# A change to a kernel

A Trainium2 kernel in raw Bass. Each change is traced through the code before it is run; then its result is given, and at the end why.

## The inputs

From the reference program:

~~~python
kernel_name = 'mk_perceiver_d1_seqx_r2_522e7c'
~~~

The reference program's inputs, by name, type and shape:

~~~text
x: float32 [1, 256, 512]
ctx_1024: float32 [1, 25088, 512]
L0_xattn_Wq: float32 [512, 512]
L0_xattn_Wk: float32 [512, 512]
L0_xattn_Wv: float32 [512, 512]
L0_xattn_gq: float32 [32]
L0_xattn_bq: float32 [32]
L0_xattn_gk: float32 [32]
L0_xattn_bk: float32 [32]
L0_xattn_Wp: float32 [512, 512]
L0_xattn_bp: float32 [512]
L0_attn_qkv_w: float32 [512, 1536]
L0_attn_qkv_b: float32 [1536]
L0_attn_out_w: float32 [512, 512]
L0_attn_out_b: float32 [512]
L0_ffn_ln_g: float32 [512]
L0_ffn_ln_b: float32 [512]
L0_ffn_router_w: float32 [512, 8]
L0_ffn_up_W: float32 [8, 512, 2048]
L0_ffn_up_b: float32 [8, 2048]
L0_ffn_down_W: float32 [8, 2048, 512]
L0_ffn_down_b: float32 [8, 512]
L0_ffn_spec0_W: float32 [2, 2048, 2048]
L0_ffn_spec0_b: float32 [2, 2048]
L0_ffn_ln0_g: float32 [2, 2048]
L0_ffn_ln0_b: float32 [2, 2048]
L0_ffn_spec1a_W: float32 [2, 2048, 1024]
L0_ffn_spec1a_b: float32 [2, 1024]
L0_ffn_spec1b_W: float32 [2, 1024, 2048]
L0_ffn_spec1b_b: float32 [2, 2048]
L0_ffn_ln1_g: float32 [2, 2048]
L0_ffn_ln1_b: float32 [2, 2048]
L0_ffn_spec2_W: float32 [2, 2048, 2048]
L0_ffn_spec2_b: float32 [2, 2048]
~~~

## The kernel

This version passes the check below. Parts that the changes do not touch are left out, as marked.

~~~python
from contextlib import ExitStack
import concourse.bass as bass
from concourse import mybir
TOK, C, H, D = 256, 512, 16, 32
NK = 25088
P = 128
TT, CT = TOK // P, C // P
KT = NK // P
HG = P // D
NG = H // HG
# ... lines 11 to 16 stand in the diff
LAYERS = [
    ("up0", "gelu", 4, "xn", "h1", 0),
    ("up1", "gelu", 4, "xn", "h2", 1),
    ("spec0", "norm", 16, "h1", "pre", 0),
    ("spec1a", "gelu", 16, "h2", "h1", 1),
    ("spec1b", "norm", 8, "h1", "pre", 1),
    ("down0", "down", 16, "h2", "y", 0),
    ("up2", "gelu", 4, "xn", "h1", 2),
    ("spec2", "gelu", 16, "h1", "h2", 2),
    ("down2", "down", 16, "h2", "y", 2),
    ("up3", "gelu", 4, "xn", "h2", 3),
# ... lines 28 to 36 left out
LAST_READER = {"up0": ("down1", 1), "up1": ("down3", 1), "spec1a": ("spec0", 0), "norm spec0": ("spec1a", 0),
               "up2": ("spec1b", 0), "spec2": ("down0", 0), "norm spec1b": ("spec2", 0), "up3": ("down2", 0)}
# ... lines 39 to 53 left out
CHUNK_BASE, FILL_BASE, EARLY_BASE, STAGE_BASE = {}, {}, {}, {}
# ... lines 55 to 62 left out
SOURCE = {"spec0": "up0", "spec1a": "up1", "spec1b": "spec1a", "spec2": "up2",
          "down0": "spec0", "down1": "spec1b", "down2": "spec2", "down3": "up3"}
COLS, BIAS_COLS = {}, 0
# ... lines 66 to 72 left out
def perceiver_block(nc, a, out, NKT=KT):
    f32, f32r = mybir.dt.float32, mybir.dt.float32r
    ALU, ACT, AX = mybir.AluOpType, mybir.ActivationFunctionType, mybir.AxisListType.X
    nq = (NKT - 4) // UNROLL
    life = ExitStack()
    with life:
        def sb(name, shape, dt=f32, scope=life):
            return scope.enter_context(nc.sbuf_tensor(name, shape, dt))
        def ps(name, shape, scope):
            return scope.enter_context(nc.psum_tensor(name, shape, f32))
# ... lines 83 to 85 left out
        def once(name):
            if name not in named:
                named[name] = sem(name)
            return named[name]
# ... lines 90 to 104 left out
        for i in range(WR):
            if i == WR // 2:
                late_slots = ExitStack()
                qkv_w = sb("qkv_w", [P, CT, 3 * C], f32, late_slots)
                wp = sb("wp", [P, CT, C], f32, late_slots)
# ... lines 110 to 114 left out
        xn = sb("x_norm", [P, TT, C])
        ident = sb("ident", [P, P])
        neg_half = sb("neg_half", [P, 1])
        stat = sb("stat", [P, 4, 32])
        row_stat = sb("row_stat", [P, TT, 6])
        row_mean = sb("row_mean", [P, TT, 2])
# ... lines 121 to 124 left out
        rows = sb("bias_rows", [P, 5, C], f32, early)
        out_w = sb("out_w", [P, CT, C], f32, early)
        lnv = sb("ln_rows", [P, 2, C], f32, early)
        attn = ExitStack()
        raw = [sb(f"ctx_raw{i}", [P, CT, P], f32, attn) for i in range(4)]
        ctx_hi = [sb(f"ctx_hi{i}", [P, CT, P], f32r, attn) for i in range(2)]
        ctx_lo = [sb(f"ctx_lo{i}", [P, CT, P], f32r, attn) for i in range(2)]
        wk_hi = sb("wk_hi", [P, CT, C], f32r, attn)
        wk_lo = sb("wk_lo", [P, CT, C], f32r, attn)
        wv_hi = sb("wv_hi", [P, CT, C], f32r, attn)
        wv_lo = sb("wv_lo", [P, CT, C], f32r, attn)
        q_hi = sb("q_hi", [P, NG, TOK], f32r, attn)
        q_lo = sb("q_lo", [P, NG, TOK], f32r, attn)
        k_c = sb("k_centred", [P, H, D], f32, attn)
        k_sq = sb("k_sq", [P, H, D], f32, attn)
        k_var = sb("k_var", [P, 3, H], f32, attn)
        k_eps = sb("k_eps", [P, 1], f32, attn)
        k_n = sb("k_n", [P, H, D], f32, attn)
        kt_hi = [sb(f"kt_hi{i}", [P, NG, P], f32r, attn) for i in range(2)]
        kt_lo = [sb(f"kt_lo{i}", [P, NG, P], f32r, attn) for i in range(2)]
        v_sb = [sb(f"v_sb{i}", [P, C], f32, attn) for i in range(4)]
        probs = [early_probs, [sb(f"odd_probs{i}", [P, HG, 2, TOK], f32, attn) for i in range(2)]]
        zeros = probs[1][1][:, 0].rearrange("p j t -> p (j t)")
        psum_a = ExitStack()
        o_ps = ps("o_ps", [P, NG, TOK], psum_a)
        kv_ps = ps("kv_ps", [P, 2, C], psum_a)
        s_ps = ps("s_ps", [P, HG, 2, TOK], psum_a)
# ... lines 152 to 173 stand in the diff
        pre = sb("pre", [P, FT, TOK], f32, ffn)
        stage = [sb(f"stage{i}", [P, TOK], f32, ffn) for i in range(4)]
        sq = [sb(f"sq{i}", [P, 4, TOK], f32, ffn) for i in range(2)]
        sq_total = sb("sq_total", [P, 4, TOK], f32, ffn)
        hid["xn"] = (sb("xn_hi", [P, CT, TOK], f32r, ffn), sb("xn_lo", [P, CT, TOK], f32r, ffn))
        gate_t = sb("gate_t", [E, TOK], f32, ffn)
        mean_w = sb("mean_w", [P, P], f32, ffn)
# ... lines 181 to 186 left out
        y_ps = ps("y_ps", [P, TT, C], psum_f)
        f_ps = ps("f_ps", [P, 4, 512], psum_f)
        m_ps = ps("m_ps", [P, 2, 512], psum_f)
# ... lines 190 to 193 left out
        nx_t, nx = pre[:, 0:CT], as_rows(pre[:, 8:12])
        q_turned_in = s_ps[:, 0:2].rearrange("p a b t -> p (a b) t")
        k_dram = [nc.dram_tensor(f"k_dram{i}", (P, HG, C // HG), f32).ap() for i in range(2)]
# ... lines 197 to 207 left out
        s_made, probs_made, av_made = sem("s_made"), sem("probs_made"), sem("av_made")
# ... lines 209 to 221 left out
        def wait(eng, s, v):
            if not isinstance(v, int) or v > 0:
                eng.wait_ge(s, v)
# ... lines 225 to 238 left out
        def per_row(ap2, n):
            return ap2.unsqueeze(2).to_broadcast([ap2.shape[0], ap2.shape[1], n])
        def repeat(ap2, n):
            return ap2.unsqueeze(1).to_broadcast([ap2.shape[0], n, ap2.shape[1]])
# ... lines 243 to 262 left out
        def _(sp):
            for name, dst in (("x", x), ("wq", wq), ("wk", wk), ("wv", wv), ("head_vecs", head_vecs)):
                sp.dma_start(dst[:], a[name]).then_inc(once(name + "_in"), 16)
            def load_ctx(it, r):
                wait(sp, ctx_lo_made, n_of(it, r, 1, -3))
# ... lines 268 to 275 left out
            for name, dst in (("bias_rows", rows), ("out_w", out_w), ("ln_rows", lnv),
                              ("router_w", router_w), ("down_b", down_b), ("bias_cols", vec)):
                sp.dma_start(dst[:], a[name]).then_inc(once(name + "_in"), 16)
            sp.wait_ge(once("q_parts_made"), 1)
            for name, dst in (("wp", wp), ("qkv_w", qkv_w)):
                sp.dma_start(dst[:], a[name]).then_inc(once(name + "_in"), 16)
            def put_keys(it, r):
                sp.wait_ge(k_blocked, n_of(it, r, 1, 1))
                for b in range(HG):
                    sp.dma_start(k_dram[r % 2][:, b].rearrange("(q d) n -> d q n", q=HG),
                                 k_blocks[r % 2][b * D:(b + 1) * D]).then_inc(k_put[r % 2], 16)
            def get_keys(it, r):
                sp.wait_ge(k_put[r % 2], moved(it, r, HG))
# ... lines 289 to 308 left out
        def _(pool):
            g = nc.gpsimd
            own, count = sem("pool_own"), [0]
            def link(ins):
                count[0] += 1
                ins.then_inc(own, 1)
                pool.wait_ge(own, count[0])
            def deviations(n, tag):
                pool.wait_ge(once(tag + "_var"), 1)
                g.tensor_tensor(stat[:, 2, 0:n], stat[:, 3, 0:n], neg_half[:].to_broadcast([P, n]),
                                ALU.pow).then_inc(once(tag + "_dev"), 1)
# ... lines 320 to 322 left out
            link(g.affine_select(out=ident[:], in_=ident[:], compare_op=ALU.not_equal, fill=1.0,
                                 base=0, pattern=[[-1, P]], channel_multiplier=1))
            c3 = centre[:].rearrange("p (b d) -> p b d", b=HG)
            link(g.memset(centre[:], -1.0 / D))
            link(g.affine_select(out=c3, in_=c3, compare_op=ALU.is_ge, fill=0.0, base=0,
                                 pattern=[[-D, HG], [0, D]], channel_multiplier=1))
            link(g.affine_select(out=c3, in_=c3, compare_op=ALU.is_ge, fill=0.0, base=D - 1,
                                 pattern=[[D, HG], [0, D]], channel_multiplier=-1))
            g.tensor_tensor(centre[:], centre[:], ident[:], ALU.add).then_inc(once("consts"), 1)
# ... lines 332 to 334 left out
            def low_part(it, r):
                pool.wait_ge(ctx_hi_made, n_of(it, r, 1, 1))
                wait(pool, v_made, n_of(it, r, 1, -1))
                g.tensor_tensor(ctx_lo[r % 2][:], raw[r % 4][:], ctx_hi[r % 2][:].bitcast(f32),
                                ALU.subtract).then_inc(ctx_lo_made, 1)
            def deviation(it, r):
                pool.wait_ge(k_sum_made, n_of(it, r, 1, 1))
                g.tensor_tensor(k_var[:, 1], k_var[:, 0], k_eps[:].to_broadcast([P, H]), ALU.add)\
                    .then_inc(k_var_made, 1)
                pool.wait_ge(k_var_made, n_of(it, r, 1, 1))
                wait(pool, k_normed, n_of(it, r))
                g.tensor_tensor(k_var[:, 2], k_var[:, 1], neg_half[:].to_broadcast([P, H]), ALU.pow)\
# ... lines 347 to 353 left out
            deviations(TT * H, "q")
            deviation(0, 0)
            step(0, 1)
            step(0, 2)
            step(0, 3)
            with pool.Fori(0, nq - 1) as it:
                for r in range(4, 8):
                    step(it, r)
            for r in range(4, 8):
                step(nq - 1, r, last=(r == 7))
# ... lines 364 to 386 stand in the diff
            def sigmoid(it, r, half):
                act.wait_ge(s_made, n_of(it, r, 2, half + 1))
                wait(act, av_made, n_of(it, r, 2, half - 1))
                s.activation(probs[r % 2][half][:], s_ps[:], ACT.Sigmoid).then_inc(probs_made, 1)
            def square(it, r):
                act.wait_ge(k_made, n_of(it, r, 1, 1))
                wait(act, k_sum_made, n_of(it, r))
                s.activation(k_sq[:].rearrange("p h d -> p (h d)"), kv_ps[:, 0], ACT.Square,
                             scale=float(D) ** -0.5).then_inc(k_sq_made, 1)
                wait(act, k_normed, n_of(it, r))
                s.activation(k_c[:].rearrange("p h d -> p (h d)"), kv_ps[:, 0], ACT.Copy)\
# ... lines 398 to 407 left out
            two_tiles(0, 2)
            with act.Fori(0, nq) as it:
                two_tiles(it, 4)
                two_tiles(it, 6)
            for half in range(2):
                sigmoid(nq, 2, half)
# ... lines 414 to 420 stand in the diff
                s.activation(w_hi[i][:], w_raw[i % RAW][:], ACT.Copy).then_inc(w_hi_made, 1)
# ... lines 422 to 430 stand in the diff
            def column(key, half, q, per_q, more):
                first, per = COLS[key]
                i = at(half, per, q, per_q, first + more)
                return vec[:, i:i + 1] if isinstance(i, int) else vec[:, bass.ds(i, 1)]
            def wait_free(half, writer):
                reader, back = LAST_READER[writer]
                if half >= back:
                    act.wait_ge(w_used, (half - back) * CHUNKS_HALF + CHUNK_BASE[reader] + CHUNKS[reader] + 4)
            def apply(half, norm, n):
                k0 = NORMS.index(norm)
                act.wait_ge(scaled, half * 8 + 4 * k0 + n // 4 + 1)
                act.wait_ge(h_made, half * TILES_HALF + STAGE_BASE[norm] + n + 1)
                if n == 0:
                    wait_free(half, "norm " + norm)
                targets = [stage[n % 4][:], hid[NORM_OUT[norm]][0][:, n]]
                for dst in targets[:1] if vector_high(norm, n) else targets:
                    ins = s.activation(dst, pre[:, n], ACT.Gelu if k0 == 0 else ACT.Identity,
# ... lines 448 to 450 left out
            def squares(half, norm):
                k0 = NORMS.index(norm)
# ... lines 453 to 457 left out
            for half in range(HALVES):
                for name, kind, kt, src, dst, e in LAYERS:
                    per = OUT_TILES[name] // CHUNKS[name]
                    if half == 0 and name == "spec0":
                        act.wait_ge(once("logits_less_max"), 1)
                        s.activation(rt[:, 1], rt[:, 0], ACT.Exp).then_inc(once("router_exp"), 1)
                    if kind == "gelu":
                        wait_free(half, name)
                    for q in quads(act, name, kt):
                        for i in range(4):
# ... lines 468 to 494 left out
                            step, norm = hook(name, q, i)
# ... lines 496 to 498 left out
        def _(dve):
            v = nc.vector
            own, count = sem("dve_own"), [0]
            def link(ins):
                count[0] += 1
                ins.then_inc(own, 1)
                dve.wait_ge(own, count[0])
                return ins
            def low(half, q, base, i):
                dve.wait_ge(w_hi_made, at(half, CHUNKS_HALF, q, 4, base + i + 1))
                v.tensor_tensor(w_lo[i][:], w_raw[i % RAW][:], w_hi[i][:].bitcast(f32), ALU.subtract)\
                    .then_inc(w_lo_made, 1)
            def row_stats(src, tag):
# ... lines 512 to 514 left out
                v.tensor_scalar(stat[:, 3, 0:TT], row_mean[:, :, 1], 1e-5, None, ALU.add)\
                    .then_inc(once(tag + "_var"), 1)
                dve.wait_ge(once(tag + "_dev"), 1)
            def layernorm_rows(dst, src, tag):
                row_stats(src, tag)
                for i in range(TT):
                    v.tensor_scalar(dst[:, i], src[:, i], row_mean[:, i, 0:1], stat[:, 2, i:i + 1],
                                    ALU.subtract, ALU.mult).then_inc(once(tag + "n_made"), 1)
            def layernorm(dst, src, cen, sqr, eps, tag, meanwhile):
# ... lines 524 to 527 left out
                dve.sem_inc(once(tag + "_read"), 1)
                link(v.tensor_tensor(sqr, cen, cen, ALU.mult))
                link(v.tensor_reduce(stat[:, 1, 0:n], sqr, AX, ALU.add))
                v.tensor_scalar(stat[:, 3, 0:n], stat[:, 1, 0:n], 1.0 / w, eps, ALU.mult, ALU.add)\
                    .then_inc(once(tag + "_var"), 1)
                meanwhile()
                dve.wait_ge(once(tag + "_dev"), 1)
                link(v.tensor_tensor(dst, cen, per_row(stat[:, 2, 0:n], w), ALU.mult))
            def high_part(it, r):
# ... lines 537 to 542 left out
                wait(dve, v_made, n_of(it, r, 1, -1))
                v.tensor_copy(ctx_hi[r % 2][:], raw[r % 4][:]).then_inc(ctx_hi_made, 1)
            def split_keys(it, r):
                dve.wait_ge(k_moved[r % 2], moved(it, r))
                wait(dve, s_made, n_of(it, r, 2, -2))
# ... lines 548 to 551 left out
                v.tensor_tensor(lo, rows_, hi.bitcast(f32), ALU.subtract).then_inc(kt_lo_made, 1)
            def copy_values(it, r):
                dve.wait_ge(v_made, n_of(it, r, 1, 1))
                wait(dve, av_made, n_of(it, r, 2, -4))
                v.tensor_copy(v_sb[r % 4][:], kv_ps[:, 1]).then_inc(v_copied, 1)
            def sum_squares(it, r):
                dve.wait_ge(k_sq_made, n_of(it, r, 1, 1))
                v.tensor_reduce(k_var[:, 0], k_sq[:], AX, ALU.add).then_inc(k_sum_made, 1)
            def normalise(it, r):
                dve.wait_ge(k_kept, n_of(it, r, 1, 1))
                dve.wait_ge(k_dev_made, n_of(it, r, 1, 1))
                wait(dve, k_blocked, n_of(it, r))
# ... lines 564 to 566 left out
                wait(dve, kt_lo_made, n_of(it, r, 1, -1))
                v.transpose(k_blocks[r % 2][:].rearrange("p q (g k) -> p q g k", g=NG),
                            k_n[:].rearrange("p (g q) d -> p q g d", g=NG)).then_inc(k_blocked, 1)
# ... lines 570 to 588 left out
            v.tensor_copy(x_t[:], o_ps[:]).then_inc(once("x_t_made"), 1)
# ... lines 590 to 594 left out
            dve.sem_inc(once("wk_split"), 1)
# ... lines 596 to 603 left out
            gq, bq, gk, bk = (repeat(head_vecs[:, i], TT * H) for i in range(4))
            link(v.tensor_tensor(qn, qn, gq, ALU.mult))
            link(v.tensor_tensor(qn, qn, bq, ALU.add))
            link(v.tensor_scalar(big[0][:], big[0][:], float(D) ** -0.5, None, ALU.mult))
            link(v.tensor_tensor(tmp, qn, bk, ALU.mult))
            link(v.tensor_reduce(stat[:, 0, 0:TT * H], tmp, AX, ALU.add))
            link(v.tensor_tensor(qn, qn, gk, ALU.mult))
            link(v.tensor_tensor(tmp[:, :, 0:D - 1], qn[:, :, 0:D - 1],
                                 qn[:, :, D - 1:D].to_broadcast([P, TT * H, D - 1]), ALU.subtract))
            v.tensor_copy(tmp[:, :, D - 1], stat[:, 0, 0:TT * H]).then_inc(once("q_rows_made"), 1)
            dve.wait_ge(once("q_turned"), 1)
            link(v.tensor_copy(q_hi[:], q_turned_in))
            v.tensor_tensor(q_lo[:], q_turned_in, q_hi[:].bitcast(f32), ALU.subtract)\
# ... lines 617 to 621 left out
            split_keys(0, 0)
            normalise(0, 1)
            copy_values(0, 1)
            two_tiles(0, 2)
            with dve.Fori(0, nq - 1) as it:
                two_tiles(it, 4)
                two_tiles(it, 6)
# ... lines 629 to 698 stand in the diff
                rows_ = slice(i * P, (i + 1) * P)
                dve.wait_ge(once("nx_turned"), i + 1)
                link(v.tensor_copy(xn_hi[:, :, rows_], turned[i]))
                v.tensor_tensor(xn_lo[:, :, rows_], turned[i], xn_hi[:, :, rows_].bitcast(f32),
                                ALU.subtract).then_inc(once("xn_split"), 1)
# ... lines 704 to 713 stand in the diff
                lg = m_ps[:, 0, 0:TT * E].rearrange("p (t e) -> p t e", t=TT)
                link(v.tensor_reduce(rt[:, 2, :, 0], lg, AX, ALU.max))
                v.tensor_tensor(rt[:, 0], lg, per_row(rt[:, 2, :, 0], E), ALU.subtract)\
                    .then_inc(once("logits_less_max"), 1)
            def router_gates():
                dve.wait_ge(once("router_exp"), 1)
                link(v.tensor_reduce(rt[:, 2, :, 0], rt[:, 1], AX, ALU.add))
                link(v.reciprocal(rt[:, 2, :, 1], rt[:, 2, :, 0]))
                link(v.tensor_tensor(rt[:, 3], rt[:, 1], per_row(rt[:, 2, :, 1], E), ALU.mult))
                dve.wait_ge(once("router_consts"), 1)
                shape = [P, TT, E, E]
                mine = rt[:, 3].unsqueeze(3).to_broadcast(shape)
                others = rt[:, 3].unsqueeze(2).to_broadcast(shape)
                link(v.tensor_tensor(cmp[0][:], others, mine, ALU.is_gt))
                link(v.tensor_tensor(cmp[1][:], others, mine, ALU.is_equal))
                link(v.tensor_tensor(cmp[1][:], cmp[1][:], lower[:].unsqueeze(1).to_broadcast(shape), ALU.mult))
                link(v.tensor_tensor(cmp[0][:], cmp[0][:], cmp[1][:], ALU.add))
                link(v.tensor_reduce(rt[:, 4], cmp[0][:], AX, ALU.add))
                link(v.tensor_scalar(rt[:, 4], rt[:, 4], 2.0, None, ALU.is_lt))
                link(v.tensor_tensor(rt[:, 5], rt[:, 4], rt[:, 3], ALU.mult))
                link(v.tensor_reduce(rt[:, 2, :, 0], rt[:, 5], AX, ALU.add))
                link(v.reciprocal(rt[:, 2, :, 1], rt[:, 2, :, 0]))
                v.tensor_tensor(rt[:, 5], rt[:, 5], per_row(rt[:, 2, :, 1], E), ALU.mult)\
                    .then_inc(once("gates"), 1)
            def low_tile(half, q, per_q, name, dst, n):
# ... lines 739 to 742 left out
                v.tensor_tensor(lo, stage[n % 4][:], hi.bitcast(f32), ALU.subtract).then_inc(h_made, 1)
            def low_applied(half, norm, n):
                dve.wait_ge(applied, half * (2 * FT) + FT * NORMS.index(norm) + n + 1)
# ... lines 746 to 748 left out
                v.tensor_tensor(lo, stage[n % 4][:], hi.bitcast(f32), ALU.subtract).then_inc(h_made, 1)
            def normalisation(half, step, norm):
                k0 = NORMS.index(norm) if norm else 0
                var, root, scratch = moment[:, 1], moment[:, 2], moment[:, 3]
                if step == "mean":
# ... lines 754 to 756 left out
                    for k in range(4):
                        part = pre[:, 4 * k:4 * k + 4]
# ... lines 759 to 786 left out
                if step == "scale":
                    for k in range(4):
                        part = pre[:, 4 * k:4 * k + 4]
                        v.tensor_tensor(part, part, repeat(root, 4), ALU.mult).then_inc(scaled, 1)
# ... lines 791 to 797 left out
            def add_expert(half, name, e, i):
# ... lines 799 to 804 left out
                v.scalar_tensor_tensor(x[:, i], y_ps[:, i], rt[:, 5, i, (E // 2) * half + e:(E // 2) * half + e + 1],
                                       x[:, i], ALU.mult, ALU.add).then_inc(y_read, 1)
            def router_step(name, q, i):
# ... lines 808 to 810 left out
                if (name, q, i) == ("spec1b", 1, 0):
                    dve.wait_ge(once("x_with_rows"), 1)
                    for t in range(TT):
                        dve.wait_ge(y_made, t + 1)
                        v.tensor_tensor(x[:, t], x[:, t], y_ps[:, t], ALU.add).then_inc(y_read, 1)
# ... lines 816 to 843 left out
        def _(pe):
            t = nc.tensor
            def turn_rows(dst, src_rows, made, turned):
                for i in range(TT):
                    pe.wait_ge(once(made), i + 1)
                    for c in range(CT):
                        ins = t.transpose(dst(c, i), src_rows[:, i, c * P:(c + 1) * P], ident[:])
                    ins.then_inc(once(turned), 1)
            pe.wait_ge(once("consts"), 1)
            pe.wait_ge(once("wk_in"), 16)
            for c in range(CT):
                for b in range(CT):
                    dst = s_ps[:, c, b // 2, (b % 2) * P:(b % 2 + 1) * P]
# ... lines 857 to 866 left out
            def project(it, r, which, c, n):
                hi, lo = ((wk_hi, wk_lo), (wv_hi, wv_lo))[which]
                left, right = ((ctx_hi, hi), (ctx_lo, hi), (ctx_hi, lo))[n]
                ins = t.matmul(kv_ps[:, which], left[r % 2][:, c], right[:, c],
                               start=(c == 0 and n == 0), stop=(c == CT - 1 and n == 2))
                if c == CT - 1 and n == 2:
                    ins.then_inc((k_made, v_made)[which], 1)
            def projection(it, r, first, last):
                for m in range(first, last):
                    if m == 0:
                        pe.wait_ge(ctx_lo_made, n_of(it, r, 1, 1))
                        wait(pe, k_kept, n_of(it, r))
                    if m == 12:
                        wait(pe, v_copied, n_of(it, r))
                    project(it, r, m // 12, m % 12 // 3, m % 3)
            def scores(it, r, half):
                pe.wait_ge(kt_lo_made, n_of(it, r, 1, 1))
                wait(pe, probs_made, n_of(it, r, 2, half))
                hi, lo = kt_hi[r % 2], kt_lo[r % 2]
                for j in range(2):
                    grp = 2 * half + j
                    for n, (k, q) in enumerate(((hi, q_hi), (hi, q_lo), (lo, q_hi))):
                        for h in range(HG):
                            own = slice(D * h, D * h + D)
# ... lines 891 to 893 left out
            def attend(it, r, half):
                pe.wait_ge(probs_made, n_of(it, r, 2, half + 1))
                pe.wait_ge(v_copied, n_of(it, r, 1, 1))
                for j in range(2):
                    grp = 2 * half + j
                    for h in range(HG):
                        first = P * grp + D * h
                        ins = t.matmul(o_ps[D * h:D * h + D, grp], v_sb[r % 4][:, first:first + D],
                                       probs[r % 2][half][:, h, j], start=False, stop=False, skip_group_check=True)
                ins.then_inc(av_made, 1)
# ... lines 904 to 919 left out
            ins.then_inc(av_made, 2)
# ... lines 921 to 924 left out
            for grp in range(NG):
                for i in range(TT):
                    ins = t.transpose(q_turned_in[:, grp, i * P:(i + 1) * P],
                                      big[1][:, i, grp * P:(grp + 1) * P], ident[:])
            ins.then_inc(once("q_turned"), 1)
            pe.wait_ge(once("q_parts_made"), 1)
            pe.sem_inc(w_used, 2)
# ... lines 932 to 936 left out
            scores(nq, 2, 0)
            for tile in (0, 1):
                for half in range(2):
                    attend(nq, tile, half)
            scores(nq, 2, 1)
            scores(nq, 3, 0)
            for half in range(2):
                attend(nq, 2, half)
# ... lines 945 to 1009 stand in the diff
                    pe.wait_ge(once("nx_t_made"), TT)
                    pe.wait_ge(once("router_w_in"), 16)
                    for t_ in range(TT):
                        for c in range(CT):
                            ins = t.matmul(m_ps[:, 0, t_ * E:(t_ + 1) * E], nx_t[:, c, t_ * P:(t_ + 1) * P],
                                           router_w[:, c], start=(c == 0), stop=(c == CT - 1))
                    ins.then_inc(once("logits"), 1)
                if (name, q, i) == ("spec1a", 1, 3):
                    pe.wait_ge(once("gates"), 1)
                    pe.wait_ge(mean_copied, 1)
                    for t_ in range(TT):
                        ins = t.transpose(m_ps[0:E, 0, TOK + t_ * P:TOK + (t_ + 1) * P], rt[:, 5, t_], ident[:])
# ... lines 1022 to 1028 left out
            def moments(half, step, norm):
                k0 = NORMS.index(norm) if norm else 0
# ... lines 1031 to 1040 left out
            for half in range(HALVES):
                for name, kind, kt, src, dst, e in LAYERS:
# ... lines 1043 to 1046 left out
                    def source(k):
                        if src != "xn":
                            made = STAGE_BASE[SOURCE[name]] + k + 1 + 4
                            pe.wait_ge(h_made, half * TILES_HALF + made)
                    for q in quads(pe, name, kt):
                        for i in range(4):
# ... lines 1053 to 1068 left out
                            for j in range(per):
# ... lines 1070 to 1073 left out
                                cols = slice(j * P, (j + 1) * P)
# ... lines 1075 to 1107 left out
        for name, kind, kt, src, dst, e in LAYERS:
# ... lines 1109 to 1143 left out
~~~

## The check

Each version is built for the chip and then run in the instruction-level simulator with its race detector on. The run must end, and the outputs must be finite and agree with the reference within bounds. A version can fail by a data race, a semaphore race, a deadlock, NaN or inf, wrong values, a read of memory that it has not written, or a refusal by the build. The simulator fills memory that was never written with NaN and refuses most reads of bytes that still belong to an earlier tile. The race detector takes semaphore waits and drains, with what follows from them, as order. Queue order serves between TensorE's matmuls and transposes, except in the row-tile case below; on another engine it does not order a compute instruction's write after an earlier compute instruction's read, whatever the distance. It also counts as data races, when nothing orders them, two engines on one PSUM bank and 32-partition quadrant, reads included; two matmuls from different row tiles of one tiling mode into one bank and quadrant; and two Pool instructions in which different Q7 cores both read or both write the same 16 partitions, the cores being counted from each operand's start partition. A wait on an engine's compute instruction covers its earlier compute instructions. Most reads of SBUF or PSUM bytes last written under another tensor's name are refused, padding included.

## Change 1, to the kernel above

~~~diff
--- before.py
+++ after.py
@@ -11,6 +11,7 @@
 F, E, HALVES = 2048, 8, 2
 FT = F // P
 UNROLL = 4
+Q, K, V = 0, 1, 2
 CHUNK = 2048
 WR = 4
 RAW = 2
@@ -152,22 +153,27 @@
         psum_a.close()
         attn.close()
         mid = ExitStack()
+        qkv = sb("qkv", [P, TT, 3 * C], f32, mid)
+        qk_t = sb("qk_t", [P, 2, NG, TOK], f32, mid)
+        first_scores = sb("first_scores", [P, HG, NG, P], f32, mid)
+        later_scores = sb("later_scores", [P, HG, NG, P], f32, mid)
+        mid_t = sb("mid_t", [P, CT, TOK], f32, mid)
+        causal = sb("causal", [P, P], f32, mid)
+        ones = sb("ones", [P, P], f32, mid)
+        norm = sb("norm", [P, TT, H], f32, mid)
         o_t = sb("o_t", [P, NG, TOK], f32, mid)
-        qkv = sb("qkv", [P, TT, 3 * C], f32, mid)
         qk_min = sb("qk_min", [P, TT, 2 * C], f32, mid)
-        qk_max = sb("qk_max", [P, TT, 2 * C], f32, mid)
-        ones = sb("ones", [P, D], f32, mid)
-        qk_t = sb("qk_t", [P, 2, NG, TOK], f32, mid)
-        mid_t = sb("mid_t", [P, CT, TOK], f32, mid)
-        causal = sb("causal", [P, TOK + P], f32, mid)
-        masked = [sb(f"masked{i}", [P, TOK + P], f32, mid) for i in range(8)]
-        lin_norm = sb("lin_norm", [P, CT, TOK], f32, mid)
+        qk_new = sb("qk_new", [P, TT, 2 * C], f32, mid)
         mid.close()
         early.close()
         psum_m = ExitStack()
-        pm = ps("pm", [P, 4, 512], psum_m)
-        po = ps("po", [P, 4, 512], psum_m)
+        mid_ps = ps("mid_ps", [P, 8, 512], psum_m)
         psum_m.close()
+        cross_bank, x1_bank, key_sum_bank = (2, 3), ((4, 5), (6, 7)), (4, 5)
+        piece_bank = {(0, K): 0, (0, Q): 1, (0, V): 6, (1, K): 7, (1, Q): 2, (1, V): 3}
+        turned_bank = {(0, K): 0, (0, Q): 1, (1, K): 7, (1, Q): 2}
+        old_bank, new_bank = (0, 1, 4, 6), (2, 3, 5, 7)
+        first_values_bank, later_values_bank, self_bank = 5, (4, 0), (6, 7)
         ffn = ExitStack()
         hid = {n: (sb(f"{n}_hi", [P, FT, TOK], f32r, ffn), sb(f"{n}_lo", [P, FT, TOK], f32r, ffn))
                for n in ("h1", "h2")}
@@ -364,23 +370,28 @@
             pool.wait_ge(once("xn_made"), TT)
             pool.wait_ge(once("bias_rows_in"), 16)
             g.tensor_tensor(x[:], x[:], repeat(rows[:, 0], TT), ALU.add).then_inc(once("x_offset"), 1)
-            pool.wait_ge(once("attention_done"), 2)
+            pool.wait_ge(once("o_low"), 1)
+            pool.wait_ge(once("o_high"), 1)
             link(g.memset(causal[:], 1.0))
-            for first, n in ((0, TOK), (TOK, P)):
-                link(g.affine_select(out=causal[:, first:first + n], in_=causal[:, first:first + n],
-                                     compare_op=ALU.is_ge, fill=0.0, base=0, pattern=[[1, n]],
-                                     channel_multiplier=-1))
+            link(g.affine_select(out=causal[:], in_=causal[:], compare_op=ALU.is_ge, fill=0.0, base=0,
+                                 pattern=[[1, P]], channel_multiplier=-1))
             g.memset(ones[:], 1.0).then_inc(once("mid_consts"), 1)
-            deviations(TT, "x1")
+            def half_deviations(tag, first, n):
+                for i in range(TT):
+                    pool.wait_ge(once(tag + "_var"), i + 1)
+                    cols = slice(first + n * i, first + n * (i + 1))
+                    g.tensor_tensor(stat[:, 2, cols], stat[:, 3, cols], neg_half[:].to_broadcast([P, n]),
+                                    ALU.pow).then_inc(once(tag + "_dev"), 1)
+            half_deviations("x1", 0, 1)
             pool.wait_ge(once("x1n_made"), TT)
             g.tensor_tensor(x[:], x[:], repeat(rows[:, 1], TT), ALU.add).then_inc(once("x1_offset"), 1)
-            pool.wait_ge(once("x2_made"), TT)
+            pool.wait_ge(once("x2_made"), 1)
             link(g.memset(mean_w[:], 1.0 / F))
             link(g.memset(lower[:], 1.0))
             g.affine_select(out=lower[:], in_=lower[:], compare_op=ALU.is_ge, fill=0.0, base=-1,
                             pattern=[[1, E], [-1, E]], channel_multiplier=0)\
                 .then_inc(once("router_consts"), 1)
-            deviations(2 * TT, "x2")
+            half_deviations("x2", 4, 2)
         @block.scalar
         def _(act):
             s = nc.scalar
@@ -414,7 +425,7 @@
             for half in range(2):
                 sigmoid(nq, 3, half)
             act.wait_ge(av_made, 2 * (NKT + 1))
-            s.activation(o_t[:, 2:4], o_ps[:, 2:4], ACT.Copy).then_inc(once("attention_done"), 1)
+            s.activation(o_t[:, 2:4], o_ps[:, 2:4], ACT.Copy).then_inc(once("o_high"), 1)
             def high(half, q, base, i):
                 act.wait_ge(w_in[i % RAW], at(half, 8 * CHUNKS_HALF, q, 32, 8 * base + 16 * (i // 2 + 1)))
                 act.wait_ge(w_used, at(half, CHUNKS_HALF, q, 4, base + i + 1))
@@ -422,9 +433,40 @@
             high(0, 0, 0, 0)
             high(0, 0, 0, 1)
             for i in range(TT):
-                act.wait_ge(once("qk_min_made"), i + 1)
-                s.activation(qk_min[:, i], qk_min[:, i], ACT.Exp).then_inc(once("qk_exp"), 1)
+                act.wait_ge(once("x1n_turned"), i + 1)
+                s.activation(mid_t[:, 2:4, i * P:(i + 1) * P],
+                             mid_ps[:, x1_bank[i][1], 0:2 * P].rearrange("p (c t) -> p c t", c=2),
+                             ACT.Copy).then_inc(once("x1_t_high"), 1)
+            def exponential(i, which):
+                act.wait_ge(once("qk_min_made"), 2 * i + (1 if which == K else 2))
+                part = qk_min[:, i, which * C:(which + 1) * C]
+                s.activation(part, part, ACT.Exp).then_inc(once("qk_exp"), 1)
+            def copy_turned(i, which):
+                act.wait_ge(once("qk_turned"), 2 * i + (1 if which == K else 2))
+                s.activation(qk_t[:, which, :, i * P:(i + 1) * P],
+                             mid_ps[:, turned_bank[i, which]].rearrange("p (g t) -> p g t", g=NG),
+                             ACT.Copy).then_inc(once("qk_t_made"), 1)
+            for i in range(TT):
+                exponential(i, K)
+                exponential(i, Q)
+            copy_turned(0, K)
+            copy_turned(0, Q)
+            copy_turned(1, K)
+            copy_turned(1, Q)
+            act.wait_ge(once("piece_made"), 3 * TT)
             high(0, 0, 0, 2)
+            act.wait_ge(once("first_values"), 1)
+            s.activation(mid_t[:, :, 0:P], mid_ps[:, first_values_bank].rearrange("p (c t) -> p c t", c=CT),
+                         ACT.Copy).then_inc(once("first_values_t"), 1)
+            act.wait_ge(once("old_scores"), 1)
+            for h in (3, 2, 0, 1):
+                s.activation(first_scores[:, h], mid_ps[:, old_bank[h]].rearrange("p (g t) -> p g t", g=NG),
+                             ACT.Copy).then_inc(once("old_copied"), 1)
+            for j in range(2):
+                act.wait_ge(once("later_values"), j + 1)
+                s.activation(mid_t[:, 2 * j:2 * j + 2, P:TOK],
+                             mid_ps[:, later_values_bank[j], 0:TOK].rearrange("p (c t) -> p c t", c=2),
+                             ACT.Copy).then_inc(once("later_values_t"), 1)
             high(0, 0, 0, 3)
             act.sem_inc(f_read, 4)
             act.wait_ge(once("bias_cols_in"), 16)
@@ -629,70 +671,85 @@
             two_tiles(nq - 1, 4)
             two_tiles(nq - 1, 6)
             split_keys(nq, 3)
-            dve.wait_ge(av_made, 2 * (NKT + 1))
-            v.tensor_copy(o_t[:, 0:2], o_ps[:, 0:2]).then_inc(once("attention_done"), 1)
+            dve.wait_ge(av_made, 2 * (NKT + 1) - 1)
+            v.tensor_copy(o_t[:, 0:2], o_ps[:, 0:2]).then_inc(once("o_low"), 1)
             dve.wait_ge(once("x_offset"), 1)
             for i in range(TT):
                 dve.wait_ge(once("cross_made"), i + 1)
-                link(v.tensor_tensor(x[:, i], x[:, i], pm[:, i], ALU.add))
-            layernorm_rows(xn, x, "x1")
+                link(v.tensor_tensor(x[:, i], x[:, i], mid_ps[:, cross_bank[i]], ALU.add))
+                link(v.bn_stats(row_stat[:, i], x[:, i]))
+                link(v.bn_aggr(row_mean[:, i], row_stat[:, i]))
+                v.tensor_scalar(stat[:, 3, i:i + 1], row_mean[:, i, 1:2], 1e-5, None, ALU.add)\
+                    .then_inc(once("x1_var"), 1)
+            for i in range(TT):
+                dve.wait_ge(once("x1_dev"), i + 1)
+                v.tensor_scalar(xn[:, i], x[:, i], row_mean[:, i, 0:1], stat[:, 2, i:i + 1],
+                                ALU.subtract, ALU.mult).then_inc(once("x1n_made"), 1)
             for i in range(TT):
                 dve.wait_ge(once("x1n_turned"), i + 1)
-                v.tensor_copy(mid_t[:, :, i * P:(i + 1) * P],
-                              po[:, i].rearrange("p (c t) -> p c t", c=CT)).then_inc(once("x1_t_made"), 1)
+                v.tensor_copy(mid_t[:, 0:2, i * P:(i + 1) * P],
+                              mid_ps[:, x1_bank[i][0], 0:2 * P].rearrange("p (c t) -> p c t", c=2))\
+                    .then_inc(once("x1_t_low"), 1)
+            def with_bias(i, which, n):
+                dve.wait_ge(once("piece_made"), n)
+                return v.tensor_tensor(qkv[:, i, which * C:(which + 1) * C], mid_ps[:, piece_bank[i, which]],
+                                       rows[:, 2 + which], ALU.add)
+            def feature(i, which):
+                n = 3 * i + (1 if which == K else 2)
+                part = slice(which * C, (which + 1) * C)
+                link(with_bias(i, which, n))
+                v.tensor_scalar(qk_min[:, i, part], qkv[:, i, part], 0.0, None, ALU.min)\
+                    .then_inc(once("qk_min_made"), 1)
+                dve.wait_ge(once("qk_exp"), 2 * i + (1 if which == K else 2))
+                return v.scalar_tensor_tensor(qk_new[:, i, part], qkv[:, i, part], 0.0, qk_min[:, i, part],
+                                              ALU.max, ALU.add)
+            def normalise_queries(i):
+                by_head = [t[:, i, 0:C].rearrange("p (h d) -> p h d", h=H) for t in (qk_min, qk_new)]
+                dve.wait_ge(once("key_sums"), i + 1)
+                link(v.tensor_tensor(qk_min[:, i, 0:C], mid_ps[:, key_sum_bank[i]], qk_new[:, i, 0:C], ALU.mult))
+                link(v.tensor_reduce(norm[:, i], by_head[0], AX, ALU.add))
+                link(v.tensor_scalar(norm[:, i], norm[:, i], 1e-6, None, ALU.add))
+                link(v.reciprocal(norm[:, i], norm[:, i]))
+                v.tensor_tensor(by_head[1], by_head[1], per_row(norm[:, i], D), ALU.mult)\
+                    .then_inc(once("queries_made"), 1)
             low(0, 0, 0, 0)
-            low(0, 0, 0, 1)
             for i in range(TT):
-                dve.wait_ge(once("qkv_made"), i + 1)
-                link(v.tensor_tensor(qkv[:, i], pm[:, 0:3].rearrange("p a b -> p (a b)"),
-                                     rows[:, 2:5].rearrange("p a b -> p (a b)"), ALU.add))
-                dve.sem_inc(once("qkv_copied"), 1)
-                v.tensor_scalar(qk_min[:, i], qkv[:, i, 0:2 * C], 0.0, None, ALU.min)\
-                    .then_inc(once("qk_min_made"), 1)
-                link(v.tensor_scalar(qk_max[:, i], qkv[:, i, 0:2 * C], 0.0, None, ALU.max))
-                dve.wait_ge(once("qk_exp"), i + 1)
-                v.tensor_tensor(qk_max[:, i], qk_max[:, i], qk_min[:, i], ALU.add)\
-                    .then_inc(once("qk_made"), 1)
-            for i in range(TT):
-                dve.wait_ge(once("qk_turned"), i + 1)
-                for k in range(2):
-                    v.tensor_copy(qk_t[:, k, :, i * P:(i + 1) * P],
-                                  po[:, 2 * i + k].rearrange("p (g t) -> p g t", g=NG))\
-                        .then_inc(once("qk_t_made"), 1)
+                feature(i, K).then_inc(once("keys_made"), 1)
+                link(feature(i, Q))
+                if i == 0:
+                    with_bias(i, V, 3).then_inc(once("values_made"), 1)
+                normalise_queries(i)
+                if i == 0:
+                    low(0, 0, 0, 1)
+            with_bias(1, V, 6).then_inc(once("values_made"), 1)
             dve.wait_ge(once("mid_consts"), 1)
-            for h in range(H):
-                dve.wait_ge(once("lin_scores"), h + 1)
-                wait(dve, once("lin_used"), h // HG - 1)
-                v.tensor_tensor(masked[h % 8][:], pm[:, h % 4, 0:TOK + P], causal[:], ALU.mult)\
-                    .then_inc(once("lin_masked"), 1)
-            for grp in range(NG):
-                dve.wait_ge(once("lin_used"), grp + 1)
-                values, weights = po[:, grp, 0:TOK], po[:, grp, TOK:2 * TOK]
-                link(v.tensor_scalar(lin_norm[:, grp], weights, 1e-6, None, ALU.add))
-                link(v.reciprocal(lin_norm[:, grp], lin_norm[:, grp]))
-                v.tensor_tensor(mid_t[:, grp], values, lin_norm[:, grp], ALU.mult)\
-                    .then_inc(once("lin_t_made"), 1)
-            low(0, 0, 0, 2)
-            low(0, 0, 0, 3)
+            dve.wait_ge(once("first_scores"), 1)
+            for h in range(HG):
+                v.tensor_tensor(first_scores[:, h], mid_ps[:, old_bank[h]].rearrange("p (g t) -> p g t", g=NG),
+                                repeat(causal[:], NG), ALU.mult).then_inc(once("first_masked"), 1)
+            dve.wait_ge(once("new_scores"), 1)
+            for h in range(HG):
+                v.tensor_tensor(later_scores[:, h], mid_ps[:, new_bank[h]].rearrange("p (g t) -> p g t", g=NG),
+                                repeat(causal[:], NG), ALU.mult).then_inc(once("later_masked"), 1)
             dve.wait_ge(once("x1_offset"), 1)
+            dve.wait_ge(once("ln_rows_in"), 16)
             for i in range(TT):
                 dve.wait_ge(once("self_made"), i + 1)
-                v.tensor_tensor(x[:, i], x[:, i], pm[:, 2 + i], ALU.add).then_inc(once("x2_made"), 1)
-            dve.wait_ge(once("x2_made"), TT)
-            for i in range(TT):
+                link(v.tensor_tensor(x[:, i], x[:, i], mid_ps[:, self_bank[i]], ALU.add))
+                dve.sem_inc(once("x2_made"), 1)
                 link(v.bn_stats(row_stat[:, i], x[:, i]))
                 link(v.bn_aggr(row_mean[:, i], row_stat[:, i]))
-            v.tensor_scalar(stat[:, 3, 0:TT], row_mean[:, :, 1], 1.0 + 1e-5, 1e-10, ALU.mult, ALU.add)
-            v.tensor_scalar(stat[:, 3, TT:2 * TT], row_mean[:, :, 1], 1e-5, None, ALU.add)\
-                .then_inc(once("x2_var"), 1)
-            dve.wait_ge(once("ln_rows_in"), 16)
-            for i in range(TT):
+                v.tensor_scalar(stat[:, 3, 4 + 2 * i:5 + 2 * i], row_mean[:, i, 1:2], 1.0 + 1e-5, 1e-10,
+                                ALU.mult, ALU.add)
+                v.tensor_scalar(stat[:, 3, 5 + 2 * i:6 + 2 * i], row_mean[:, i, 1:2], 1e-5, None, ALU.add)\
+                    .then_inc(once("x2_var"), 1)
                 link(v.scalar_tensor_tensor(nx[:, i], x[:, i], row_mean[:, i, 0:1], lnv[:, 0],
                                             ALU.subtract, ALU.mult))
-            dve.wait_ge(once("x2_dev"), 1)
-            for i in range(TT):
-                v.scalar_tensor_tensor(nx[:, i], nx[:, i], stat[:, 2, i:i + 1], lnv[:, 1],
+                dve.wait_ge(once("x2_dev"), i + 1)
+                v.scalar_tensor_tensor(nx[:, i], nx[:, i], stat[:, 2, 4 + 2 * i:5 + 2 * i], lnv[:, 1],
                                        ALU.mult, ALU.add).then_inc(once("nx_made"), 1)
+                if i == 0:
+                    low(0, 0, 0, 2)
             turned = [y_ps[:, i].rearrange("p (c t) -> p c t", c=CT) for i in range(TT)]
             xn_hi, xn_lo = hid["xn"]
             for i in range(TT):
@@ -704,10 +761,11 @@
             for i in range(TT):
                 v.tensor_copy(nx_t[:, :, i * P:(i + 1) * P], turned[i]).then_inc(once("nx_t_made"), 1)
             for i in range(TT):
-                v.tensor_scalar(xn[:, i], x[:, i], row_mean[:, i, 0:1], stat[:, 2, TT + i:TT + i + 1],
+                v.tensor_scalar(xn[:, i], x[:, i], row_mean[:, i, 0:1], stat[:, 2, 5 + 2 * i:6 + 2 * i],
                                 ALU.subtract, ALU.mult).then_inc(once("xn_rows_made"), 1)
             dve.wait_ge(once("xn_rows_made"), TT)
             v.tensor_tensor(x[:], x[:], xn[:], ALU.add).then_inc(once("x_with_rows"), 1)
+            low(0, 0, 0, 3)
             dve.sem_inc(h_made, 4)
             def router_logits():
                 dve.wait_ge(once("logits"), 1)
@@ -945,65 +1003,99 @@
             scores(nq, 3, 1)
             for half in range(2):
                 attend(nq, 3, half)
-            pe.wait_ge(once("attention_done"), 2)
+            def cross(c, i):
+                return t.matmul(mid_ps[:, cross_bank[i]], o_t[:, c, i * P:(i + 1) * P], wp[:, c],
+                                start=(c == 0), stop=(c == CT - 1))
             pe.wait_ge(once("wp_in"), 16)
+            pe.wait_ge(once("o_low"), 1)
+            for c in range(2):
+                for i in range(TT):
+                    cross(c, i)
+            pe.wait_ge(once("o_high"), 1)
             for i in range(TT):
+                cross(2, i)
+                cross(3, i).then_inc(once("cross_made"), 1)
+            turn_rows(lambda c, i: mid_ps[:, x1_bank[i][c // 2], c % 2 * P:(c % 2 + 1) * P], xn, "x1n_made",
+                      "x1n_turned")
+            def piece(i, which):
+                pe.wait_ge(once("x1_t_low"), TT if which == V else i + 1)
+                pe.wait_ge(once("x1_t_high"), i + 1)
                 for c in range(CT):
-                    ins = t.matmul(pm[:, i], o_t[:, c, i * P:(i + 1) * P], wp[:, c],
-                                   start=(c == 0), stop=(c == CT - 1))
-                ins.then_inc(once("cross_made"), 1)
-            turn_rows(lambda c, i: po[:, i, c * P:(c + 1) * P], xn, "x1n_made", "x1n_turned")
+                    ins = t.matmul(mid_ps[:, piece_bank[i, which]], mid_t[:, c, i * P:(i + 1) * P],
+                                   qkv_w[:, c, which * C:(which + 1) * C], start=(c == 0), stop=(c == CT - 1))
+                ins.then_inc(once("piece_made"), 1)
+            def key_sums(i):
+                pe.wait_ge(once("mid_consts"), 1)
+                for j in range(i + 1):
+                    pe.wait_ge(once("keys_made"), j + 1)
+                    ins = t.matmul(mid_ps[:, key_sum_bank[i]], (causal if j == i else ones)[:],
+                                   qk_new[:, j, C:2 * C], start=(j == 0), stop=(j == i))
+                ins.then_inc(once("key_sums"), 1)
+            def turn(i, which):
+                pe.wait_ge(once("keys_made" if which == K else "queries_made"), i + 1)
+                for grp in range(NG):
+                    ins = t.transpose(mid_ps[:, turned_bank[i, which], grp * P:(grp + 1) * P],
+                                      qk_new[:, i, which * C + grp * P:which * C + (grp + 1) * P], ident[:])
+                ins.then_inc(once("qk_turned"), 1)
+            def lin_scores(banks, keys, queries, made):
+                for grp in range(NG):
+                    for h in range(HG):
+                        own = slice(D * h, D * h + D)
+                        ins = t.matmul(mid_ps[:, banks[h], grp * P:(grp + 1) * P],
+                                       qk_t[own, K, grp, keys * P:(keys + 1) * P],
+                                       qk_t[own, Q, grp, queries * P:(queries + 1) * P], start=True, stop=True)
+                ins.then_inc(once(made), 1)
+            def lin_values(dst, grp, keys, scores, start, stop):
+                for h in range(HG):
+                    first = 2 * C + P * grp + D * h
+                    ins = t.matmul(dst[D * h:D * h + D], qkv[:, keys, first:first + D], scores[:, h, grp],
+                                   start=start, stop=stop, skip_group_check=True)
+                return ins
             pe.wait_ge(once("qkv_w_in"), 16)
-            for i in range(TT):
-                pe.wait_ge(once("x1_t_made"), i + 1)
-                wait(pe, once("qkv_copied"), i)
-                for k in range(3):
-                    for c in range(CT):
-                        ins = t.matmul(pm[:, k], mid_t[:, c, i * P:(i + 1) * P],
-                                       qkv_w[:, c, k * C:(k + 1) * C], start=(c == 0), stop=(c == CT - 1))
-                ins.then_inc(once("qkv_made"), 1)
+            for which in (K, Q, V):
+                piece(0, which)
+            key_sums(0)
+            piece(1, K)
+            piece(1, Q)
+            turn(0, K)
+            turn(0, Q)
+            key_sums(1)
+            piece(1, V)
             pe.sem_inc(w_used, 2)
-            for i in range(TT):
-                pe.wait_ge(once("qk_made"), i + 1)
-                for k in range(2):
-                    for grp in range(NG):
-                        ins = t.transpose(po[:, 2 * i + k, grp * P:(grp + 1) * P],
-                                          qk_max[:, i, k * C + grp * P:k * C + (grp + 1) * P], ident[:])
-                ins.then_inc(once("qk_turned"), 1)
-            def lin_scores(h):
-                grp, first = h // HG, D * (h % HG)
-                q, k = (qk_t[first:first + D, i, grp] for i in range(2))
-                pe.wait_ge(once("qk_t_made"), 2 * TT)
-                wait(pe, once("lin_masked"), h - 3)
-                t.matmul(pm[:, h % 4, 0:TOK], k[:, 0:P], q, start=True, stop=True)
-                t.matmul(pm[:, h % 4, TOK:TOK + P], k[:, P:TOK], q[:, P:TOK], start=True, stop=True)\
-                    .then_inc(once("lin_scores"), 1)
-            def lin_values(grp):
-                pe.wait_ge(once("lin_masked"), HG * (grp + 1))
-                for j in range(2):
-                    for i in range(TT):
-                        for h in range(HG):
-                            head = HG * grp + h
-                            left = ones[:] if j else qkv[:, i, 2 * C + D * head:2 * C + D * (head + 1)]
-                            ins = t.matmul(po[D * h:D * h + D, grp, j * TOK + i * P:(j + 1) * TOK],
-                                           left, masked[head % 8][:, i * TOK:TOK + i * P],
-                                           start=(i == 0), stop=(i == TT - 1), skip_group_check=True)
-                ins.then_inc(once("lin_used"), 1)
-            pe.wait_ge(once("mid_consts"), 1)
-            for h in range(HG):
-                lin_scores(h)
+            pe.wait_ge(once("qk_t_made"), 2)
+            pe.wait_ge(once("values_made"), 1)
+            lin_scores(old_bank, 0, 0, "first_scores")
+            turn(1, K)
+            turn(1, Q)
+            pe.wait_ge(once("first_masked"), HG)
             for grp in range(NG):
-                if grp + 1 < NG:
-                    for h in range(HG):
-                        lin_scores(HG * (grp + 1) + h)
-                lin_values(grp)
-            pe.wait_ge(once("lin_t_made"), NG)
+                ins = lin_values(mid_ps[:, first_values_bank, grp * P:(grp + 1) * P], grp, 0, first_scores,
+                                 True, True)
+            ins.then_inc(once("first_values"), 1)
+            pe.wait_ge(once("qk_t_made"), 4)
+            lin_scores(old_bank, 0, 1, "old_scores")
+            pe.wait_ge(once("first_values_t"), 1)
+            pe.wait_ge(once("values_made"), 2)
+            lin_scores(new_bank, 1, 1, "new_scores")
             pe.wait_ge(once("out_w_in"), 16)
-            for i in range(TT):
-                for c in range(CT):
-                    ins = t.matmul(pm[:, 2 + i], mid_t[:, c, i * P:(i + 1) * P], out_w[:, c],
-                                   start=(c == 0), stop=(c == CT - 1))
-                ins.then_inc(once("self_made"), 1)
+            pe.wait_ge(once("old_copied"), 1)
+            for c in range(CT):
+                ins = t.matmul(mid_ps[:, self_bank[0]], mid_t[:, c, 0:P], out_w[:, c],
+                               start=(c == 0), stop=(c == CT - 1))
+            ins.then_inc(once("self_made"), 1)
+            pe.wait_ge(once("old_copied"), HG)
+            pe.wait_ge(once("later_masked"), HG)
+            for j in range(2):
+                for grp in (2 * j, 2 * j + 1):
+                    dst = mid_ps[:, later_values_bank[j], (grp - 2 * j) * P:(grp - 2 * j + 1) * P]
+                    lin_values(dst, grp, 0, first_scores, True, False)
+                    ins = lin_values(dst, grp, 1, later_scores, False, True)
+                ins.then_inc(once("later_values"), 1)
+            for c in range(CT):
+                pe.wait_ge(once("later_values_t"), c // 2 + 1)
+                ins = t.matmul(mid_ps[:, self_bank[1]], mid_t[:, c, P:TOK], out_w[:, c],
+                               start=(c == 0), stop=(c == CT - 1))
+            ins.then_inc(once("self_made"), 1)
             turn_rows(lambda c, i: y_ps[:, i, c * P:(c + 1) * P], nx, "nx_made", "nx_turned")
             def router(name, q, i):
                 if (name, q, i) == ("up1", 0, 0):
~~~

### Trace

1. The hunks in order.
 - Constants `Q, K, V = 0, 1, 2`.
 - The `mid` SBUF tensors are reordered: `qkv` first, new `first_scores`, `later_scores`, `norm`, `qk_new`; `pm`/`po` become `mid_ps` [P, 8, 512]; bank tables are added.
 - Pool: `attention_done` becomes `o_low` and `o_high`; `causal` is [P, P]; `half_deviations`; the `x2_made` wait drops to 1.
 - ScalarE: `o_high`, then copies and exponentials between `high` calls.
 - VectorE: the middle block is rewritten; `low(0,0,0,3)` moves to the end; the `o_low` wait becomes `2 * (NKT + 1) - 1`.
 - TensorE: the middle block is rewritten.

2. SBUF space per partition: the `mid` scope. Old: o_t 4096, qkv 12288, qk_min and qk_max 8192 each, ones 128, qk_t 8192, mid_t 4096, causal 1536, masked 8×1536 = 12288, lin_norm 4096: 63104 bytes. New: qkv 12288, qk_t 8192, first and later scores 8192 each, mid_t 4096, causal 512, ones 512, norm 128, o_t 4096, qk_min 8192, qk_new 8192: 62592. It shrinks. PSUM is 8 banks before and after.

3. Attention end. `ins.then_inc(av_made, 2)` primes 2, and NKT tiles × 2 halves follow, so the final value is 2·NKT + 2. The last `attend(nq, 3, 1)` covers groups 2 and 3; the one before covers 0 and 1. VectorE waits 2(NKT+1) − 1, which is after `attend(nq, 3, 0)`, and copies `o_ps[:, 0:2]`. `o_ps` is [P, 4, 256] fp32 = 4096 bytes: groups 0 and 1 fill bank 0, groups 2 and 3 bank 1. The last attend writes bank 1 only, so there is no bank clash.

4. What does the early `o_t[:, 0:2]` write overlap in SBUF? `attn.close()` precedes `mid`, so `mid` reuses `attn` bytes (from `ctx_raw0`). Attend(nq, 3, 1) still reads `v_sb[3]` and `probs[1][1]`. Attn offsets: raw 4×2048 = 8192; ctx_hi 4096 → 12288; ctx_lo 4096 → 16384; wk_hi, wk_lo, wv_hi, wv_lo 8192 each → 49152; q_hi and q_lo 4096 each → 57344; k_c 2048 → 59392; k_sq → 61440; k_var 192 → 61632; k_eps 4, padded perhaps to 32, → about 61664; k_n → 63712; kt_hi, kt_lo 2×2048 each → 71904; v_sb from there, probs later. Mid offsets: qkv 0–12288, qk_t to 20480, first_scores 28672, later_scores 36864, mid_t 40960, causal 41472, ones 41984, norm 42112, o_t 42112–46208. So `o_t` lies in `wv_lo` (40960–49152). Its last reader is projection of the last tile, far earlier on TensorE; the wait on `av_made` covers it. The old first placement would have been `ctx_raw`. The reordering is consistent with this.

5. ScalarE writes `o_t[:, 2:4]` after the full count. Pool waits on both before `causal` and `ones`, at 40960–41984, in `wv_lo`. Fine. `xn` writes are outside.

6. Cross. `cross_bank` (2, 3) held `kv_ps` (banks 2 and 3). The first `cross` waits `o_low`, which VectorE posts after its `kv_ps` reads; ScalarE's `k_c` copy from `kv_ps[:, 0]` preceded the last scores, which were reached through k_kept, normalise and kt_lo_made. `s_ps` is banks 4–7. The c = 0, 1 half of cross waits on `o_low` and not on `o_high`, and runs while ScalarE may read `o_ps` bank 1: different banks. Is a group interleaved? Order (c0,i0), (c0,i1), (c1,i0), … with separate banks, so each `start` clears its own bank. `wp` is a late slot waited at 16.

7. x1: VectorE reads bank 2+i after `cross_made` i+1. For i=0 the TensorE works on bank 3. Good. `x1_var` increments twice; Pool waits i+1, writes `stat[:, 2, i]`, posts `x1_dev`. Its `stat[:, 3, i]` read versus later writes: x2 uses columns 4 to 7, distinct. `row_stat` linking holds. `x[:, i]` write linked. Pool adds `rows[:,1]` to `x` after `x1n_made` 2. Good.

8. `turn_rows` for x1: banks 4..7 via c//2. Bank 4–7 were `s_ps`; last reader is the ScalarE sigmoid of (nq,3,1), before attend on `probs_made`. For i=0 c 0,1 go to bank 4, c 2,3 to bank 5; `x1n_turned` follows. VectorE reads bank 4, ScalarE 5; i=1: 6 and 7. Disjoint. ScalarE writes `mid_t` 36864–40960, in `wk/wv` areas, after av_made. Fine.

9. Pieces. (0,K) → bank 0: previous reader is VectorE's `o_ps` copy, covered by `o_low`. (0,Q) → bank 1: reader ScalarE, covered by `o_high`. (0,V) → bank 6: readers VectorE's x1_t_low for i=1, waited by `TT if which == V`. (1,K) → bank 7: ScalarE's i=1, waited `x1_t_high` 2. (1,Q) → bank 2 and (1,V) → bank 3: cross readers passed through `x1n_made`. key_sums(0) → bank 4: VectorE's i=0 low read, done. key_sums(1) → bank 5: ScalarE i=0 high, done.

10. VectorE order: K0, Q0, V0, normalise 0, low 1, K1, Q1, normalise 1, V1. `piece_made` order on TensorE: K0=1, Q0=2, V0=3, K1=4, Q1=5, V1=6. `feature` n = 3i+1 or 3i+2: 1, 2, 4, 5; V 3 and 6. Correct. The `rows[:, 2 + which]` indices match qkv order. `bias_rows_in`: Pool waited it before `x_offset`, which VectorE awaited.

11. Exponentials: `qk_min_made` 1, 2, 3, 4 map to 2i+1 and 2i+2 in K, Q order. ScalarE does them in that order. Does ScalarE's program deadlock? Exponential(1,Q) needs VectorE Q1, which needs normalise 0 (key_sums 1), piece (1,Q). TensorE reaches piece(1,K), (1,Q) after key_sums(0), which needs keys_made 1. No `qk_t` wait there. turn(0,Q) needs `queries_made` 1. key_sums(1) needs keys_made 2, which needs exp(1,K). Progress.

12. Is the feature right? new = max(qkv,0) + exp(min(qkv,0)): equal to the old. `scalar_tensor_tensor` reads `qk_min` part after `qk_exp`; exp wrote in place. `link(feature(i,Q))`. The `keys_made` result is not linked, but VectorE's normaliser touches only columns 0:C. normalise writes `qk_min[:, i, 0:C]` after exp Q; its old read by the Q `scalar_tensor_tensor` is linked. Good.

13. Normaliser: key sum for query t is the sum over keys s ≤ t. `causal[s, t]` = 1 where t − s ≥ 0 as lhsT [s, t]: sums over s ≤ t. For i=1, j=0 uses `ones`, j=1 `causal`. Correct. Denominator is q·sum plus 1e-6, then q/denominator: mathematically equal to the old. The last op reads `norm` broadcast, linked. fp32 lhsT with fp32 rhs is legal.

14. Turn banks. turn(0,K) → bank 0: VectorE read it in K0, before `keys_made` 1. turn(0,Q) → bank 1, read in Q0; covered by `queries_made`. turn(1,K) → bank 7: read in K1, `keys_made` 2. turn(1,Q) → bank 2. `qk_turned` order on TensorE: K0 1, Q0 2, K1 3, Q1 4. ScalarE waits match 2i+1, 2i+2. `qk_t_made` 2 → tokens 0; 4 → all.

15. lin_scores(old_bank (0,1,4,6), first): bank 0 and 1 readers: ScalarE's copy_turned, covered by `qk_t_made` 2. Bank 4 was key_sums(0), read before `queries_made` 1. Bank 6 was (0,V), covered by `values_made` 1. Row tiles: h has row tile 32h and goes to bank banks[h]: each row tile has its own bank. No row-tile conflict. But is the preceding same-bank write a full-array transpose, i.e. a different tiling mode and waited? Covered by copies. `start=True` on each of four groups in one bank, disjoint columns, each single matmul: nothing accumulates.

16. first_scores masked: lhsT is keys, so output is [key, query]; causal[key, query] correct. VectorE reads bank `old_bank[h]` after `first_scores` 1, while TensorE runs turn(1,K) → bank 7 and turn(1,Q) → bank 2. Turn(1,Q) waits `queries_made` 2. VectorE: V1 read of bank 3, then masked. No clash. `first_scores` bytes 20480–28672 sit in `wk_hi`/`wk_lo`; nothing live. `qk_min`, `qk_new` at 46208–62592 overlap `wv_lo`, `q_hi`, `q_lo`, `k_c`, `k_sq`, `k_var`, `k_eps`, `k_n`; last users done before.

17. lin_values first → bank 5, column tiles 32h. Bank 5 was key_sums(1), read before `queries_made` 2, which turn(1,Q) waited. Row tile: K=128 all rows. Output [D, 128] at partitions D·h, `start=True`. The group stays in its quadrant. Columns differ per grp; single-matmul groups. Fine.

18. old_scores (keys 0, queries 1) into banks 0, 1, 4, 6 again: VectorE's mask reads done via `first_masked` 4. ScalarE copies them into `first_scores` after `old_scores`; the earlier readers of `first_scores` are TensorE's lin_values: TensorE's increment on `old_scores` is later, covers earlier ones; and VectorE's writes precede. Good. ScalarE order (3,2,0,1): `old_copied` 1 is bank 6.

19. new_scores into (2,3,5,7): bank 2 and 7 read by ScalarE, `qk_t_made` 4; bank 3 by VectorE, `values_made` 2; bank 5 by ScalarE, `first_values_t`. Covered. Then self 0 → bank 6, after `old_copied` 1. `mid_t[:, c, 0:P]` is written by ScalarE, waited. Its earlier `mid_t` readers were pieces: ScalarE waited `piece_made` 6 before. Good.

20. Later values: banks (4, 0), after `old_copied` 4 and `later_masked` 4. Accumulation: for one grp, four h with start=True in distinct quadrants, then keys 1 with start=False. The next grp's start clears bank bits of its quadrant, but the previous grp is finished. Correct. ScalarE reads bank 4 after `later_values` 1 while TensorE writes bank 0. Good. Self 1 → bank 7, whose `new_scores` reader was VectorE's `later_masked`. c=0,1 wait 1, c=2,3 wait 2. Correct.

21. Weight splitting. ScalarE's `high(0,0,0,2)` waits `w_used` ≥ base+i+1 = 3, and `w_raw[0]` reuse. Who increments? `pe.sem_inc(w_used, 2)` after q_parts, another 2 after `piece(1, V)`: 4 total. ScalarE waits `piece_made` 6 first. Slots 2 and 3 of `w_hi` and `w_lo` are the late ones (`i == WR // 2` opens qkv_w and wp): the bytes of qkv_w and wp. ScalarE waits `piece_made` 6, after every read of `qkv_w` and `wp`. VectorE's `low(0,0,0,2)` waits `w_hi_made` 3. Neither depends on something VectorE does later, because `high(3)` needs `w_used` 4, `later_values_t` and a raw slot freed by `low(1)`.

22. x2 starts early: does `nx[:, 0]` hit live `mid` bytes while later values run? In `ffn`, h1 and h2 take 65536, and `pre[:, 8:12]` starts at 73728. `early` holds at least rows 10240, out_w 8192, lnv 4096 = 22528. Relative to `mid`, `nx[:, 0]` is 51200–53248 less any unprinted early bytes: `qk_min`, dead by then. A large unprinted tensor could move it into `later_scores`. Attention needs about 91 KB outside, plus 22528, plus attn 71904 + 8192 + 16384 = 96480, near 210 KB. If only a couple of KB are hidden there, `nx` stays above `norm` at 42112. `mean_w`, near 107520, is beyond `mid`. `nx_t`, from 65536, is written after all reads.

23. y_ps banks 0 and 1: `nx_made` and `later_values_t` 2 precede the second use, and `turn_rows` comes after self 1 on TensorE. Pool's `x2_made` 1 wait guards only `mean_w` and `lower`; `half_deviations("x2", 4, 2)` covers columns 4:6 and 6:8, matching VectorE's 4+2i and 5+2i. `ln_rows_in` is waited before `lnv`.

24. Name check: the new tensor variable `norm` is read inside `normalise_queries`. ScalarE's body assigns `step, norm = hook(...)`, but does not read the tensor. VectorE's main loop is left out; an assignment to `norm` there would shadow it. The printed lines do not show one.

25. Forecast: every bank handover closes. The riskiest access is the early `nx[:, 0]` write under running `lin_values`, closed by the `mid` layout placing dead `qk_min` there and by `self_made` 1. The remaining doubts are the unprinted early tensors and the `norm` name. A pass is expected.

Verdict before the run: it passes the check (chance of passing: 84 in 100).

### Result

The version passed the check. It also gave the right result on a Trainium2 chip.

## Why change 1 passed

A near version failed with a data race:

~~~text
PsumBankConflict: PSUM bank conflict (core 0): Activation READ(mid_ps) and the earlier DVE READ(mid_ps) both use PSUM bank 4, partitions 0-31, and nothing orders them: the earlier instruction is DVE instruction #1419 and engine Activation is only synchronized with DVE instructions through #1417.
Prior Instruction I-2538 : DVE TensorCopy wait:S[x1n_turned]>=1 out=[dt.float32@mid_t_set:[[1024, 128], [256, 2], [1, 128]]] in=[dt.float32@mid_ps_set+2048:[[4096, 128], [1, 256]]]  update:S[x1_t_low]++1
[cut]
~~~

From that version to this one (the hunks that bear on the fault; 2 others are left out):

~~~diff
--- before.py
+++ after.py
@@ -170,5 +170,5 @@
         mid_ps = ps("mid_ps", [P, 8, 512], psum_m)
         psum_m.close()
-        cross_bank, x1_bank, key_sum_bank = (2, 3), (4, 5), (4, 5)
+        cross_bank, x1_bank, key_sum_bank = (2, 3), ((4, 5), (6, 7)), (4, 5)
         piece_bank = {(0, K): 0, (0, Q): 1, (0, V): 6, (1, K): 7, (1, Q): 2, (1, V): 3}
         turned_bank = {(0, K): 0, (0, Q): 1, (1, K): 7, (1, Q): 2}
@@ -436,5 +436,5 @@
                 act.wait_ge(once("x1n_turned"), i + 1)
                 s.activation(mid_t[:, 2:4, i * P:(i + 1) * P],
-                             mid_ps[:, x1_bank[i], 2 * P:4 * P].rearrange("p (c t) -> p c t", c=2),
+                             mid_ps[:, x1_bank[i][1], 0:2 * P].rearrange("p (c t) -> p c t", c=2),
                              ACT.Copy).then_inc(once("x1_t_high"), 1)
             def exponential(i, which):
@@ -688,5 +689,5 @@
                 dve.wait_ge(once("x1n_turned"), i + 1)
                 v.tensor_copy(mid_t[:, 0:2, i * P:(i + 1) * P],
-                              mid_ps[:, x1_bank[i], 0:2 * P].rearrange("p (c t) -> p c t", c=2))\
+                              mid_ps[:, x1_bank[i][0], 0:2 * P].rearrange("p (c t) -> p c t", c=2))\
                     .then_inc(once("x1_t_low"), 1)
             def with_bias(i, which, n):
@@ -1015,7 +1016,8 @@
                 cross(2, i)
                 cross(3, i).then_inc(once("cross_made"), 1)
-            turn_rows(lambda c, i: mid_ps[:, x1_bank[i], c * P:(c + 1) * P], xn, "x1n_made", "x1n_turned")
+            turn_rows(lambda c, i: mid_ps[:, x1_bank[i][c // 2], c % 2 * P:(c % 2 + 1) * P], xn, "x1n_made",
+                      "x1n_turned")
             def piece(i, which):
-                pe.wait_ge(once("x1_t_low"), i + 1)
+                pe.wait_ge(once("x1_t_low"), TT if which == V else i + 1)
                 pe.wait_ge(once("x1_t_high"), i + 1)
                 for c in range(CT):
~~~

The riskiest point is the transposed x1: VectorE and ScalarE empty it together. Both wait only for `x1n_turned` at i + 1, and nothing orders one copy against the other.

The near version had `x1_bank` = (4, 5), so for i = 0 both halves lay in bank 4. VectorE read columns `0:2 * P` and ScalarE columns `2 * P:4 * P`. The message names exactly this: DVE TensorCopy I-2538 on `mid_ps_set+2048`, which is 4 × 512 fp32 and so bank 4, against an Activation read of bank 4, partitions 0-31. Different columns do not help. The check and the PSUM page forbid two engines on one bank and quadrant at once, two reads included; the page measured that collision on trn2.

Now `x1_bank` is `((4, 5), (6, 7))` and `turn_rows` picks `x1_bank[i][c // 2]`. VectorE reads 4 then 6, ScalarE 5 then 7, so the pair never shares a bank.

The spread brings a new handover. Bank 6 is also `piece_bank` for (0, V), and VectorE's i = 1 copy reads it. `TT if which == V else i + 1` makes that piece wait for both low copies. Bank 7, used by (1, K), is freed by `x1_t_high` at 2, and the key sums in banks 4 and 5 follow the i = 0 copies.

The trace in hindsight. The forecast was right. Step 8 decided it by giving each engine its own bank (4 and 5, then 6 and 7). Step 9 closed the reuse of banks 6 and 7 through `TT if which == V` and `x1_t_high` 2. Step 25 ranked the early `nx[:, 0]` write as the riskiest access, while the near run broke at the x1 copies. Step 22's "about 91 KB outside" is a guess, and step 21's slot and raw-buffer claims rest partly on left-out lines. The pass settles, for the simulator, the unprinted early tensors and the `norm` name. The chip result is reported separately and was right.

To carry over. When a PSUM evacuation is split between VectorE and ScalarE without a wait between them, check that the halves lie in different banks or quadrants, since disjoint columns are not enough. Then check that whatever next writes each added bank waits for the copy that empties it.
